# A change to a kernel

A Trainium2 kernel in raw Bass. Each change is traced through the code before it is run; then its result is given, and at the end why.

## The inputs

From the reference program:

~~~python
kernel_name = 'mk_flamingo_gated_d2_seqx_r8_606c4e'
~~~

The reference program's inputs, by name, type and shape:

~~~text
x: float32 [128, 64, 128]
ctx_1024: float32 [128, 64, 128]
mask_1x1xSxS2_ff0: float32 [1, 1, 64, 64]
mask_BxS2_bk1: bool [128, 64]
g_xattn: float32 [2]
g_ffn: float32 [2]
L0_xattn_Wq: float32 [128, 128]
L0_xattn_bq: float32 [128]
L0_xattn_Wk: float32 [128, 128]
L0_xattn_bk: float32 [128]
L0_xattn_Wv: float32 [128, 128]
L0_xattn_bv: float32 [128]
L0_xattn_Wo: float32 [128, 128]
L0_xattn_bo: float32 [128]
L0_ffn_router_w: float32 [8, 128]
L0_ffn_w_fc: float32 [8, 128, 512]
L0_ffn_b_fc: float32 [8, 512]
L0_ffn_w_proj: float32 [8, 512, 128]
L0_ffn_b_proj: float32 [8, 128]
L1_xattn_Wq: float32 [128, 128]
L1_xattn_bq: float32 [128]
L1_xattn_Wk: float32 [128, 128]
L1_xattn_bk: float32 [128]
L1_xattn_Wv: float32 [128, 128]
L1_xattn_bv: float32 [128]
L1_ffn_W1: float32 [512, 128]
L1_ffn_b1: float32 [512]
L1_ffn_W2: float32 [128, 512]
L1_ffn_b2: float32 [128]
~~~

## The kernel

This version passes the check below. Parts that the changes do not touch are left out, as marked.

~~~python
from contextlib import ExitStack
import concourse.bass as bass
from concourse import mybir
ALU = mybir.AluOpType
ACT = mybir.ActivationFunctionType
AX_X = mybir.AxisListType.X
F32 = mybir.dt.float32
F32R = mybir.dt.float32r
BF16 = mybir.dt.bfloat16
U8 = mybir.dt.uint8
U32 = mybir.dt.uint32
P = 128
BATCH, SEQ, DM = 128, 64, 128
NTOK = BATCH * SEQ
TILES = NTOK // P
QUAD = 4
SUPERS = TILES // QUAD
ST = QUAD * P
HEADS, DH = 16, 8
GROUPS = HEADS // 2
VW = 9
# ... lines 22 to 29 stand in the diff
    wq, wk, wv, wo, bq, bk, bv, bo, mask, ctx_in = (
        g["layer0"][n] for n in ("wq", "wk", "wv", "wo", "bq", "bk", "bv", "bo", "mask", "ctx_in"))
    qk_in, w_in, loaded, x_in = (g["layer0"][n] for n in ("qk_in", "w_in", "loaded", "x_in"))
    scales = g["layer0"]["scales"]
# ... lines 34 to 172 stand in the diff
                    if later(t - 2, 2):
# ... lines 174 to 302 stand in the diff
                    if t == first:
                        dve.wait_ge(x_in[n], 16)
                    dve.bn_stats(stats[:, t], x_sb[:, t]).then_inc(scales["stats_out"], 1)
            scales_on_dve(dve, g, scales, 1, slice(FIRST, TILES))
            dve.wait_ge(scales["done"], 2)
            dve.wait_ge(consts, 8)
        def step(s, u):
            for j in range(QUAD):
                t = s * QUAD + j
                if there(t - 3, TILES):
# ... lines 313 to 381 stand in the diff
        step(s, s % 2)
    with eng.Fori(0, (SUPERS - peeled - 2) // 2) as i:
        step(i * 2 + peeled, 0)
        step(i * 2 + peeled + 1, 1)
    for s in range(SUPERS - 2, SUPERS + 2):
        step(s, s % 2)
def there(n, count):
    return not isinstance(n, int) or 0 <= n < count
def later(n, least):
    return not isinstance(n, int) or n >= least
def row(x, tile):
    return x[:, bass.ds(tile, 1), :].rearrange("p a c -> p (a c)")
def layer1_attention(nc, ctx, d, g, sb, sem):
    x_sb, ident, tg = g["x_sb"], g["ident"], g["tanh_gates"]
    stats, mean, rstd = g["stats"], g["mean"], g["rstd"]
    scales = g["gather"]["scales"]
    early = g["layer1"]
    wq, bq, mask_u8, keys_t, vals = (early[n] for n in ("wq", "bq", "mask_u8", "keys_t", "vals"))
    w_in, m_in, k_in, v_in = (early[n] for n in ("w_in", "m_in", "k_in", "v_in"))
    term_k, term_q, terms = (early[n] for n in ("term_k", "term_q", "terms"))
    xn = sb("c_xn", [P, QUAD, DM], F32)
    xn_t = sb("c_xn_t", [P, ST], F32)
    q = sb("c_q", [P, ST], F32)
    ntop = sb("c_ntop", [P, 2, QUAD], F32)
    probs = sb("c_probs", [P, 2, QUAD, P], F32)
    rsum = sb("c_rsum", [P, 2, QUAD], F32)
    gain = sb("c_gain", [P, 2, QUAD], F32)
    probs_t = sb("c_probs_t", [P, QUAD, P], F32)
    def bank(name):
        return ctx.enter_context(nc.psum_tensor(name, [P, QUAD, P], F32))
    ps_x, ps_q, ps_pt = (bank(f"c_ps_{n}") for n in ("x", "q", "pt"))
    ps_s, ps_o = ([bank(f"c_ps_{n}{u}") for u in range(2)] for n in "so")
    held, mask_ready = (sem(f"c_{n}") for n in ("held", "mask_ready"))
    x_less, xn_ready, xt_ps, xt_sb = (sem(f"c_{n}") for n in ("x_less", "xn_ready", "xt_ps", "xt_sb"))
    q_ps, q_sb = (sem(f"c_{n}") for n in ("q_ps", "q_sb"))
    s_ps, top_step, top_ready, p_ready = (sem(f"c_{n}") for n in ("s_ps", "top_step", "top_ready", "p_ready"))
    pt_ps, pt_sb, o_ps, gain_step, x_out, stats_out = (
        sem(f"c_{n}") for n in ("pt_ps", "pt_sb", "o_ps", "gain_step", "x_out", "stats_out"))
    def hold(eng):
        eng.sem_inc(held, 1)
    block = ctx.enter_context(nc.Block())
    @block.sync
    def _(sp):
        def step(s, u):
            n = s + 2
            if there(n, SUPERS) and later(n, 1):
                sp.wait_ge(k_in, n * 16)
                hold(sp)
                if later(n, 2):
                    sp.wait_ge(s_ps, n - 1)
                    hold(sp)
                sp.dma_start(keys_t[:, u], g["keys_t"][:, bass.ds(n * ST, ST)]).then_inc(k_in, 16)
            n = s + 1
            if there(n, SUPERS) and later(n, 1):
                sp.wait_ge(v_in, n * 16)
                hold(sp)
                if later(n, 2):
                    sp.wait_ge(o_ps, n - 1)
                    hold(sp)
                sp.dma_start(vals[:, 1 - u], g["values"][:, bass.ds(n * QUAD, QUAD), :]).then_inc(v_in, 16)
        sweep(sp, step)
    @block.gpsimd
    def _(pool):
        def normalise(n):
            if later(n, 1):
                pool.wait_ge(xt_ps, n)
            if isinstance(n, int) and n == FIRST // QUAD:
                pool.wait_ge(scales["done"], 2)
            four = bass.ds(n * QUAD, QUAD)
            pool.tensor_tensor(xn[:], x_sb[:, four, :], mean[:, four].unsqueeze(2).broadcast_to([P, QUAD, DM]),
                               ALU.subtract).then_inc(x_less, 1)
            pool.wait_ge(x_less, n + 1)
            pool.tensor_tensor(xn[:], xn[:], rstd[:, four].unsqueeze(2).broadcast_to([P, QUAD, DM]),
                               ALU.mult).then_inc(xn_ready, 1)
        normalise(0)
        g["gather"]["other_sums"](pool)
        pool.wait_ge(m_in, 16)
        def step(s, u):
            n = s + 2
            if there(n, SUPERS):
                if not isinstance(n, int) or n:
                    normalise(n)
                if later(n, 2):
                    pool.wait_ge(s_ps, n - 1)
                    hold(pool)
                pool.tensor_copy(term_k[0:1, u].rearrange("p t b k -> p (t b k)"),
                                 mask_u8[:, bass.ds(n, 1)].rearrange("p a k -> p (a k)")).then_inc(mask_ready, 1)
        sweep(pool, step)
    @block.scalar
    def _(act):
        act.wait_ge(w_in, 32)
        def step(s, u):
            if there(s - 1, SUPERS):
                act.wait_ge(pt_ps, s)
                if later(s - 1, 1):
                    act.wait_ge(o_ps, s - 1)
                act.activation(probs_t[:], ps_pt[:], ACT.Copy).then_inc(pt_sb, 1)
            if isinstance(s, int) and s == 0:
                scales_on_act(act, scales, 1)
            n = s + 1
            if there(n, SUPERS):
                act.wait_ge(q_ps, n + 1)
                if later(n, 1):
                    act.wait_ge(s_ps, n)
                act.activation(q[:], ps_q[:].rearrange("p a b -> p (a b)"), ACT.Identity, bias=bq[:, 0:1]).then_inc(q_sb, 1)
            if there(s, SUPERS):
                act.wait_ge(top_ready, s + 1)
                for k in range(QUAD):
                    act.activation(probs[:, u, k], ps_s[u][:, k], ACT.Exp, bias=ntop[:, u, k:k + 1],
                                   accum_out=rsum[:, u, k:k + 1]).then_inc(p_ready, 1)
            n = s + 2
            if there(n, SUPERS):
                act.wait_ge(xt_ps, n + 1)
                if later(n, 1):
                    act.wait_ge(q_ps, n)
                act.activation(xn_t[:], ps_x[:].rearrange("p a b -> p (a b)"), ACT.Copy).then_inc(xt_sb, 1)
# ... lines 498 to 500 left out
    def _(pe):
        pe.wait_ge(w_in, 32)
        def step(s, u):
            if there(s - 1, SUPERS):
                pe.wait_ge(p_ready, s * 4)
                if later(s - 1, 1):
                    pe.wait_ge(pt_sb, s - 1)
                for k in range(QUAD):
                    mm = pe.transpose(ps_pt[:, k], probs[:, 1 - u, k], ident[:])
                mm.then_inc(pt_ps, 1)
            n = s + 1
            if there(n, SUPERS):
                pe.wait_ge(xt_sb, n + 1)
                if later(n, 1):
                    pe.wait_ge(q_sb, n)
                pe.matmul(ps_q[:].rearrange("p a b -> p (a b)"), wq[:], xn_t[:], start=True, stop=True)\
                    .then_inc(q_ps, 1)
            if there(s - 1, SUPERS):
                pe.wait_ge(pt_sb, s)
                pe.wait_ge(v_in, s * 16)
                if later(s - 1, 2):
                    pe.wait_ge(x_out, s * 4 - 8)
                for k in range(QUAD):
                    mm = pe.matmul(ps_o[1 - u][:, k], probs_t[:, k], vals[:, 1 - u, k], start=True, stop=True)
                mm.then_inc(o_ps, 1)
            n = s + 2
            if there(n, SUPERS):
                pe.wait_ge(xn_ready, n + 1)
                if later(n, 1):
                    pe.wait_ge(xt_sb, n)
                for k in range(QUAD):
                    mm = pe.transpose(ps_x[:, k], xn[:, k], ident[:])
                mm.then_inc(xt_ps, 1)
            n = s + 1
            if there(n, SUPERS):
                pe.wait_ge(q_sb, n + 1)
                pe.wait_ge(k_in, n * 16 + 16)
                pe.wait_ge(mask_ready, n + 1)
                if later(n, 2):
                    pe.wait_ge(p_ready, n * 4 - 4)
                for k in range(QUAD):
                    tok = slice(P * k, P * k + P)
                    pe.matmul(ps_s[1 - u][:, k], q[:, tok], keys_t[:, 1 - u, tok], start=True, stop=False)
                    mm = pe.matmul(ps_s[1 - u][:, k], term_q[:],
                                   term_k[:, 1 - u, k].rearrange("p b k -> p (b k)"),
                                   start=False, stop=True)
                mm.then_inc(s_ps, 1)
        sweep(pe, step, peeled=4)
    @block.vector
    def _(dve):
        def step(s, u):
            if there(s - 1, SUPERS):
                dve.wait_ge(p_ready, s * 4)
                dve.reciprocal(gain[:, 1 - u], rsum[:, 1 - u]).then_inc(gain_step, 1)
                dve.wait_ge(gain_step, s * 2 - 1)
                dve.tensor_scalar(gain[:, 1 - u], gain[:, 1 - u], tg[:, 1:2], None, ALU.mult).then_inc(gain_step, 1)
            if there(s, SUPERS):
                dve.wait_ge(s_ps, s + 1)
                if later(s, 2):
                    dve.wait_ge(p_ready, s * 4 - 4)
                dve.tensor_reduce(ntop[:, u], ps_s[u][:], AX_X, ALU.max).then_inc(top_step, 1)
                dve.wait_ge(top_step, s + 1)
                dve.tensor_scalar(ntop[:, u], ntop[:, u], -1.0, None, ALU.mult).then_inc(top_ready, 1)
            p = s - 2
            if there(p, SUPERS):
                dve.wait_ge(gain_step, p * 2 + 2)
                dve.wait_ge(o_ps, p + 1)
                for k in range(QUAD):
                    xs = row(x_sb, p * QUAD + k)
                    dve.scalar_tensor_tensor(out=xs, in0=ps_o[u][:, k], scalar=gain[:, u, k:k + 1], in1=xs,
                                             op0=ALU.mult, op1=ALU.add).then_inc(x_out, 1)
                for k in range(QUAD):
                    dve.wait_ge(x_out, p * 4 + 1 + k)
# ... lines 574 to 583 left out
CHUNKS = HID // P
def layer1_ffn(nc, ctx, d, g, sb, sem):
    x_sb, ident, tg = g["x_sb"], g["ident"], g["tanh_gates"]
    mean, rstd = g["mean"], g["rstd"]
# ... lines 588 to 604 left out
        def then(ins, wait=True):
# ... lines 606 to 622 left out
    def bank(name):
        return ctx.enter_context(nc.psum_tensor(name, [P, CHUNKS, P], F32))
    ps_x = bank("d_ps_x")
    ps_h = [bank(f"d_ps_h{n}") for n in range(CHUNKS)]
    ps_y = [bank(f"d_ps_y{n}") for n in range(2)]
# ... lines 628 to 632 left out
     h_scale, x_less, b2_added, t_ready, c_ready, hq_ready, y_ps, x_out, stored) = (sem("d_" + n) for n in names)
    def hold(eng):
        eng.sem_inc(held, 1)
# ... lines 636 to 658 left out
        def step(s, u):
            n = s + 2
            if there(n, SUPERS):
                if later(n, 2):
                    pool.wait_ge(xt_ps, n - 1)
                four = bass.ds(n * QUAD, QUAD)
                pool.tensor_tensor(xq32[:, u], x_sb[:, four, :], mean[:, four].unsqueeze(2).broadcast_to([P, QUAD, DM]),
                                   ALU.subtract).then_inc(x_less, 1)
                pool.wait_ge(x_less, n + 1)
                pool.tensor_tensor(xq32[:, u], xq32[:, u], rstd[:, four].unsqueeze(2).broadcast_to([P, QUAD, DM]),
                                   ALU.mult).then_inc(n_ready, 1)
                pool.tensor_tensor(x_sb[:, four, :], x_sb[:, four, :], b2[:].unsqueeze(1).broadcast_to([P, QUAD, DM]),
                                   ALU.add).then_inc(b2_added, 1)
# ... lines 672 to 675 left out
    def _(act):
        act.wait_ge(w_in, 48)
        act.wait_ge(x_scale, 1)
        def step(s, u):
            if there(s + 2, SUPERS):
                n = s + 2
                act.wait_ge(n_ready, n + 1)
                act.activation(xq32[:, u], xq32[:, u], ACT.Identity, scale=qs[0][:, 1:2], bias=qs[0][:, 7:8])\
                    .then_inc(xt_ready, 1)
            if there(s, SUPERS):
                for c in range(CHUNKS):
                    act.wait_ge(h_ps, s * 4 + c + 1)
                    act.activation(hid[:, bass.ds(s, 1), c, :].rearrange("p a t -> p (a t)"),
                                   ps_h[c][:].rearrange("p a b -> p (a b)"), ACT.Gelu,
                                   bias=b1[:, c:c + 1], scale=outscale[:, 0:1]).then_inc(h_sb, 1)
            if there(s + 1, SUPERS):
                n = s + 1
                act.wait_ge(xt_ps, n + 1)
                if later(n, 2):
                    act.wait_ge(h_ps, n * 4 - 4)
                act.activation(xqt[:, 1 - u], ps_x[:].rearrange("p a b -> p (a b)"), ACT.Identity,
                               bias=qs[0][:, 9:10]).then_inc(xt_sb, 1)
# ... lines 698 to 703 left out
    def _(pe):
        pe.wait_ge(w_in, 48)
        def step(s, u):
            if there(s, SUPERS):
                pe.wait_ge(xt_sb, s + 1)
                for c in range(CHUNKS):
                    if later(s, 1):
                        pe.wait_ge(h_sb, s * 4 - 3 + c)
                    pe.matmul(ps_h[c][:].rearrange("p a b -> p (a b)"), wqt[:, 0, c], xqt[:, u],
                              start=True, stop=True).then_inc(h_ps, 1)
            if there(s + 1, SUPERS):
                n = s + 1
                pe.wait_ge(xq_ready, n + 1)
                if later(n, 1):
                    pe.wait_ge(xt_sb, n)
                for k in range(QUAD):
                    mm = pe.transpose(ps_x[:, k], xq32[:, 1 - u, k], ident[:])
                mm.then_inc(xt_ps, 1)
        sweep(pe, step)
        def second(s, u):
# ... lines 724 to 726 left out
            for k in range(QUAD):
                for c in range(CHUNKS):
                    mm = pe.matmul(ps_y[u][:, k], hq[:, u, c, P * k:P * k + P], wqt[:, 1, c],
# ... lines 730 to 737 left out
    def _(dve):
# ... lines 739 to 749 left out
        at = qscale(dve, qs[0], peaks[:, 0:1], peaks[:, 1:2], qstep, 0)
        dve.tensor_scalar(outscale[:, 0:1], wscale[:, 0:1], qs[0][:, 0:1], None, ALU.mult).then_inc(x_scale, 1)
        def step(s, u):
            n = s + 1
            if there(n, SUPERS):
                dve.wait_ge(xt_ready, n + 1)
                dve.tensor_scalar(xq32[:, 1 - u], xq32[:, 1 - u], qs[0][:, 8:9], qs[0][:, 6:7], ALU.max, ALU.min)\
                    .then_inc(xq_ready, 1)
            p = s - 1
            if there(p, SUPERS):
                dve.wait_ge(h_sb, p * 4 + 4)
                h = hid[:, bass.ds(p, 1)].rearrange("p a c t -> p (a c t)")
                for e, op in enumerate((ALU.max, ALU.min)):
                    dve.tensor_reduce(hpeak[:, e, bass.ds(p, 1)], h, AX_X, op).then_inc(hpeak_ready, 1)
# ... lines 764 to 770 left out
        at = qscale(dve, qs[1], hps[:, 0:1], hps[:, 1:2], qstep, at)
# ... lines 772 to 801 left out
EXPERTS = 8
RT = ST
REGION = NTOK + RT
ETILES = (2 * NTOK + EXPERTS * (RT - 1)) // RT
RW = DM + 4
SPARE = ETILES - 2 * NTOK // RT
PADDED = EXPERTS + SPARE
def mixture(nc, ctx, d, g, sb, sem):
# ... lines 810 to 815 left out
    g["keys_t"] = nc.dram_tensor("m_keys_t", (P, NTOK), F32, kind="Internal").ap()
# ... lines 817 to 821 left out
def route(nc, ctx, d, g, sem, tokens_to, wall, ball, tables, ends):
    x_sb, ident, tg, mean, rstd = g["x_sb"], g["ident"], g["tanh_gates"], g["mean"], g["rstd"]
    def sb(name, shape, dt):
        return ctx.enter_context(nc.sbuf_tensor(name, shape, dt))
    CT = 2 * QUAD
    NCH = TILES // CT
    rows = sb("r_rows", [P, TILES, 2, RW], F32)
    xn = sb("r_xn", [P, 2, CT, DM], F32)
    xn_t = sb("r_xn_t", [P, 2, QUAD, P], F32)
# ... lines 831 to 838 left out
    top = sb("r_top", [P, 2, CT], F32)
# ... lines 840 to 843 left out
    before = sb("r_before", [P, P], BF16)
    ones = sb("r_ones", [P, P], BF16)
# ... lines 846 to 850 left out
    count = sb("r_count", [P, EXPERTS], F32)
# ... lines 852 to 860 left out
    wk, wv = (sb(f"r_w{n}", [P, DM], F32) for n in "kv")
    bk = sb("r_bk", [P, 1], F32)
    bv = sb("r_bv", [P, DM], F32)
    ctx_in = sb("r_ctx_in", [P, 2, QUAD, DM], F32)
    ctx_t = sb("r_ctx_t", [P, ST], F32)
# ... lines 866 to 882 left out
     ctx_ready, ct_ps, ct_sb, k_ps, k_sb, v_ps, v_raw, v_sb, kv_out) = (sem("r_" + n) for n in names)
    raw_in = [sem(f"r_raw_in{u}") for u in range(2)]
    def hold(eng):
        eng.sem_inc(held, 1)
    def padding(eng, n, first):
        for columns, src in ((slice(0, DM), zeros[:].unsqueeze(1).broadcast_to([P, RT // P, DM])),
                             (slice(DM, RW), pad[:, n])):
# ... lines 890 to 902 left out
    with nc.Block() as block:
# ... lines 904 to 1100 left out
        def _(dve):
            STEPS = 31
# ... lines 1103 to 1214 left out
def experts(nc, ctx, d, g, sem, tokens_to, results, wall, ball, tables):
    ident = g["ident"]
    def sb(name, shape, dt):
        return ctx.enter_context(nc.sbuf_tensor(name, shape, dt))
# ... lines 1219 to 1229 left out
    to = sb("e_to", [P, 2, NR], U32)
    to_all = sb("e_to_all", [P, ETILES, NR], U32)
    weight = sb("e_weight", [P, ETILES, NR], F32)
    ps_x = ctx.enter_context(nc.psum_tensor("e_ps_x", [P, NR, P], F32))
    ps_h = [ctx.enter_context(nc.psum_tensor(f"e_ps_h{n}", [P, RT], F32)) for n in range(2)]
    ps_y = [ctx.enter_context(nc.psum_tensor(f"e_ps_y{n}", [P, RT], F32)) for n in range(2)]
    ps_r = ctx.enter_context(nc.psum_tensor("e_ps_r", [P, NR, P], F32))
# ... lines 1237 to 1241 left out
    def hold(eng):
        eng.sem_inc(held, 1)
# ... lines 1244 to 1305 left out
            def step(t, u):
                n = t - 1
                if there(n, ETILES):
                    v = 1 - u
                    pool.wait_ge(meta_ready, n * 2 + 2)
                    if later(n, 2):
                        pool.wait_ge(sent[v], (n - v) * 32)
                    hold(pool)
                    pool.tensor_copy(to[:, v], to_all[:, bass.ds(n, 1)].rearrange("p a r -> p (a r)"))\
                        .then_inc(to_ready, 1)
                    pool.wait_ge(to_ready, n + 1)
                    for r in range(NR):
                        pool.wait_ge(y_sb, n * NR + r + 1)
                        hold(pool)
                        pool.indirect_dma_start(
                            results, bass.IndirectOffsetOnAxis(ap=to[:, v, r:r + 1], axis=0),
                            y[:, v, r], None).then_inc(sent[v], 16)
# ... lines 1323 to 1444 left out
def gather(nc, ctx, d, g, sb, sem):
    x_sb, stats, ident, wscale = g["x_sb"], g["stats"], g["ident"], g["wscale"]
# ... lines 1447 to 1454 left out
    added, summed, x_out = sem("f_added"), sem("f_summed"), sem("f_x_out")
    w_in, consts, wpeak_ready, wpeaks_ready, scaled, w_ready, clamped, wt_ps, wt_sb, wt_out = (
        sem("f_" + n) for n in ("w_in", "consts", "wpeak_ready", "wpeaks_ready", "scaled", "w_ready", "clamped",
                                "wt_ps", "wt_sb", "wt_out"))
    scales = scale_buffers(sb, sem, "mid")
    ps_w = [ctx.enter_context(nc.psum_tensor(f"f_ps_w{n}", [P, CHUNKS, P], F32)) for n in range(2)]
# ... lines 1461 to 1463 left out
        "wq": sb("c_wq", [P, DM], F32), "bq": sb("c_bq", [P, 1], F32),
# ... lines 1465 to 1474 left out
        xs = x_sb[:, first * QUAD:end * QUAD, :].rearrange("p (s t) c -> p s t c", t=QUAD)
# ... lines 1476 to 1574 left out
FIRST = 3 * QUAD
X_LOADS = [(t, t + QUAD) for t in range(0, FIRST, QUAD)] + [(t, t + 13) for t in range(FIRST, TILES, 13)]
def setup(nc, ctx, d, g, sb, sem):
    x_sb, stats, ident, tg = g["x_sb"], g["stats"], g["ident"], g["tanh_gates"]
    w = g["layer0"] = {n: sb(f"a_{n}", [P, DM], F32) for n in ("wq", "wk", "wv", "wo", "bv", "bo")}
    w.update({n: sb(f"a_{n}", [P, 1], F32) for n in ("bq", "bk")})
    w["mask"] = sb("a_mask", [P, SEQ], F32)
    w["ctx_in"] = sb("a_ctx_in", [P, 2, QUAD, DM], F32)
    w.update({n: sem(f"a_{n}") for n in ("qk_in", "w_in", "loaded")})
    x_in = w["x_in"] = [sem(f"x_in{n}") for n in range(len(X_LOADS))]
    scales = w["scales"] = scale_buffers(sb, sem, "first")
    gates_in, ident_step, gates_ready = sem("gates_in"), sem("ident_step"), sem("gates_ready")
    x_view = d["x"].rearrange("(a b) s c -> (b s) a c", b=2)
    ctx_view = d["ctx_1024"].rearrange("(a b) s c -> (b s) a c", b=2)
# ... lines 1589 to 1631 left out
    room.update({n: sem(f"ln_{n}_{name}") for n in ("stats_out", "step", "var_ready", "std_ready", "done")})
    return room
def scales_on_dve(dve, g, room, nth, tiles):
    stats, mean, rstd = (g[n][:, tiles] for n in ("stats", "mean", "rstd"))
    diff, var = room["diff"][:, tiles], room["var"][:, tiles]
    step = room["step"]
    if nth or tiles.stop < TILES:
        dve.wait_ge(room["stats_out"], tiles.stop)
# ... lines 1640 to 1653 left out
def scales_on_act(act, room, nth, tiles=None):
    tiles = tiles or (slice(0, FIRST), slice(FIRST, TILES))[nth]
# ... lines 1656 to 1677 left out
def flamingo(nc, d, stages=None):
    with ExitStack() as whole:
        g = {
            "x_sb": whole.enter_context(nc.sbuf_tensor("x_sb", [P, TILES, DM], F32)),
            "stats": whole.enter_context(nc.sbuf_tensor("stats", [P, TILES, 6], F32)),
            "mean": whole.enter_context(nc.sbuf_tensor("mean", [P, TILES], F32)),
            "rstd": whole.enter_context(nc.sbuf_tensor("rstd", [P, TILES], F32)),
            "ext": whole.enter_context(nc.sbuf_tensor("ext", [P, 2, TILES], F32)),
            "wscale": whole.enter_context(nc.sbuf_tensor("wscale", [P, 2], F32)),
            "uid": 0,
            "ident": whole.enter_context(nc.sbuf_tensor("ident", [P, P], F32)),
# ... lines 1689 to 1692 left out
                def sb(name, shape, dt):
                    return shared.enter_context(nc.sbuf_tensor(name, shape, dt))
                def sem(name):
                    group_sems.append(nc.alloc_semaphore(name=name))
                    return group_sems[-1]
# ... lines 1698 to 1723 left out
~~~

## The check

Each version is built for the chip and then run in the instruction-level simulator with its race detector on. The run must end, and the outputs must be finite and agree with the reference within bounds. A version can fail by a data race, a semaphore race, a deadlock, NaN or inf, wrong values, a read of memory that it has not written, or a refusal by the build. The simulator fills memory that was never written with NaN and refuses most reads of bytes that still belong to an earlier tile. The race detector takes semaphore waits and drains, with what follows from them, as order. Queue order serves between TensorE's matmuls and transposes, except in the row-tile case below; on another engine it does not order a compute instruction's write after an earlier compute instruction's read, whatever the distance. It also counts as data races, when nothing orders them, two engines on one PSUM bank and 32-partition quadrant, reads included; two matmuls from different row tiles of one tiling mode into one bank and quadrant; and two Pool instructions in which different Q7 cores both read or both write the same 16 partitions, the cores being counted from each operand's start partition. A wait on an engine's compute instruction covers its earlier compute instructions. Most reads of SBUF or PSUM bytes last written under another tensor's name are refused, padding included.

## Change 1, to the kernel above

~~~diff
--- before.py
+++ after.py
@@ -22,8 +22,7 @@
 VB = 2 * GROUPS * VW
 FMAX = 3.4028234663852886e38
 LN_EPS = 1e-5
-Q_SLOTS = (0, 0, 1, 1, 0, 2, 1, 2)
-K_SLOTS = (0, 1, 0, 1, 2, 0, 2, 1)
+BANDS = 4
 def layer0_attention(nc, ctx, d, g, sb, sem):
     x_sb = g["x_sb"]
     ident, tg = g["ident"], g["tanh_gates"]
@@ -34,139 +33,112 @@
     stats, mean, rstd = g["stats"], g["mean"], g["rstd"]
     xn = sb("a_xn", [P, QUAD, DM], F32)
     xn_t = sb("a_xn_t", [P, ST], F32)
-    ctx_t = sb("a_ctx_t", [P, 2, ST // SEQ, 2, SEQ], F32)
-    qk = sb("a_qk", [P, 2, 2, ST], F32)
-    parts = sb("a_parts", [P, 2, 2, 3, ST], BF16)
-    stack = sb("a_stack", [P, 2, 2, GROUPS, ST], BF16)
-    VALL = QUAD * 2 * VB
-    vals = [sb(f"a_vals{u}", [P, VALL + SEQ], F32) for u in range(2)]
-    probs = sb("a_probs", [P, 4, GROUPS, 2, SEQ], F32)
+    ctx_t = sb("a_ctx_t", [P, ST], F32)
+    q_t = sb("a_q_t", [P, 2, ST], F32)
+    spread = sb("a_spread", [P, 2, QUAD, ST], F32)
+    own = sb("a_own", [P, QUAD], F32)
+    own_bk = sb("a_own_bk", [P, QUAD], F32)
+    vals = [sb(f"a_vals{u}", [P, QUAD, 2, VB], F32) for u in range(2)]
+    probs = sb("a_probs", [P, 4, HEADS, SEQ], F32)
     top = sb("a_top", [P, 4, HEADS], F32)
     probs_t = sb("a_probs_t", [P, 2, GROUPS, P], F32)
     rsum = sb("a_rsum", [P, HEADS], F32)
     heads = sb("a_heads", [P, HEADS, DH], F32)
     heads_t = sb("a_heads_t", [P, P], F32)
-    parked = nc.dram_tensor("a_parked", (2, 2, 3, P, ST), BF16, kind="Internal").ap()
-    ps_s = [ctx.enter_context(nc.psum_tensor(f"a_ps_s{j}", [P, GROUPS, SEQ], F32)) for j in range(2)]
+    ps_s = ctx.enter_context(nc.psum_tensor("a_ps_s", [P, BANDS, 2, QUAD, SEQ], F32))
     ps_pt = [ctx.enter_context(nc.psum_tensor(f"a_ps_pt{j}", [P, 4, P], F32)) for j in range(2)]
-    ps_1 = [ctx.enter_context(nc.psum_tensor(f"a_ps_1{j}", [P, ST], F32)) for j in range(2)]
-    ps_o = ctx.enter_context(nc.psum_tensor("a_ps_o", [P, 2, 256], F32))
-    ps_y = ctx.enter_context(nc.psum_tensor("a_ps_y", [P, 4, P], F32))
+    ps_1 = ctx.enter_context(nc.psum_tensor("a_ps_1", [P, QUAD, P], F32))
+    ps_o = ctx.enter_context(nc.psum_tensor("a_ps_o", [P, 512], F32))
     held = sem("a_held")
-    consts = sem("a_consts")
+    consts, own_set = sem("a_consts"), sem("a_own_set")
     xn_ready = sem("a_xn_ready")
     bo_added = sem("a_bo_added")
     xt_ps, ct_ps = sem("a_xt_ps"), sem("a_ct_ps")
     xt_sb, ct_sb = sem("a_xt_sb"), sem("a_ct_sb")
-    q_ps, k_ps, qk_sb = sem("a_q_ps"), sem("a_k_ps"), sem("a_qk_sb")
-    hi_cut, hi_off, mid_cut, split = (sem(f"a_{n}") for n in ("hi_cut", "hi_off", "mid_cut", "split"))
-    parts_parked = sem("a_parts_parked")
-    stacked = sem("a_stacked")
+    q_ps, k_ps, q_sb, k_sb = sem("a_q_ps"), sem("a_k_ps"), sem("a_q_sb"), sem("a_k_sb")
     v_ps, v_sb = sem("a_v_ps"), sem("a_v_sb")
     s_ps, s_sb = sem("a_s_ps"), sem("a_s_sb")
-    top_ready, shifted, p_ready = sem("a_top_ready"), sem("a_shifted"), sem("a_p_ready")
+    top_ready, shifted = sem("a_top_ready"), sem("a_shifted")
     pt_ps, pt_sb = sem("a_pt_ps"), sem("a_pt_sb")
     o_ps, rsum_ready, o_sb = sem("a_o_ps"), sem("a_rsum_ready"), sem("a_o_sb")
     ot_ps, ot_sb = sem("a_ot_ps"), sem("a_ot_sb")
     y_ps, x_out, stats_out = sem("a_y_ps"), sem("a_x_out"), sem("a_stats_out")
     ctx_view = d["ctx_1024"].rearrange("(a b) s c -> (b s) a c", b=2)
     def sweep(eng, step, before_first=None):
-        for s in range(-3, 1):
+        for s in range(-1, 2):
             if s == 0 and before_first:
                 before_first()
             step(s, s % 2)
         with eng.Fori(0, (SUPERS - 4) // 2) as i:
-            step(i * 2 + 1, 1)
             step(i * 2 + 2, 0)
-        for s in range(SUPERS - 3, SUPERS + 1):
+            step(i * 2 + 3, 1)
+        for s in range(SUPERS - 2, SUPERS + 1):
             step(s, s % 2)
     def hold(eng):
         eng.sem_inc(held, 1)
-    def known(n):
-        return isinstance(n, int)
-    def there(n, count):
-        return not known(n) or 0 <= n < count
-    def later(n, least):
-        return not known(n) or n >= least
     block = ctx.enter_context(nc.Block())
     @block.sync
     def _(sp):
         def step(s, u):
-            nxt = s + 3
+            nxt = s + 2
             if there(nxt, SUPERS) and later(nxt, 1):
                 sp.wait_ge(loaded, nxt * 16)
                 hold(sp)
                 if later(nxt, 2):
                     sp.wait_ge(ct_ps, nxt - 1)
                     hold(sp)
-                sp.dma_start(ctx_in[:, 1 - u], ctx_view[:, bass.ds(nxt * QUAD, QUAD), :]).then_inc(loaded, 16)
-            nxt = s + 1
-            if there(nxt, SUPERS):
-                if later(nxt, 1):
-                    sp.wait_ge(stacked, nxt * 512)
-                    hold(sp)
-                if later(nxt, 2):
-                    sp.wait_ge(s_ps, (nxt - 1) * QUAD)
-                    hold(sp)
-                sp.wait_ge(parts_parked, nxt * 16 + 16)
-                hold(sp)
-                for x in range(2):
-                    for slot, part in enumerate((Q_SLOTS, K_SLOTS)[x]):
-                        rows = parked[1 - u, x, part].rearrange("(g j e) t -> j e g t", g=GROUPS, j=2)
-                        for j in range(2):
-                            sp.dma_start(stack[64 * j + DH * slot:64 * j + DH * slot + DH, 1 - u, x], rows[j])\
-                              .then_inc(stacked, 16)
-            nxt = s + 2
-            if there(nxt, SUPERS):
-                sp.wait_ge(split, nxt + 1)
-                hold(sp)
-                if later(nxt, 2):
-                    sp.wait_ge(stacked, nxt * 512 - 512)
-                    hold(sp)
-                sp.dma_start(parked[u].rearrange("x r p t -> p x r t"), parts[:, u]).then_inc(parts_parked, 16)
+                sp.dma_start(ctx_in[:, u], ctx_view[:, bass.ds(nxt * QUAD, QUAD), :]).then_inc(loaded, 16)
         sweep(sp, step)
     @block.gpsimd
     def _(pool):
+        def normalize(n):
+            for k in range(QUAD):
+                tile = n * QUAD + k
+                pool.tensor_scalar(xn[:, k, :], row(x_sb, tile), mean[:, bass.ds(tile, 1)], rstd[:, bass.ds(tile, 1)],
+                                   ALU.subtract, ALU.mult).then_inc(xn_ready, 1)
+        def add_bias(n):
+            xs = x_sb[:, bass.ds(n * QUAD, QUAD), :]
+            pool.tensor_tensor(xs, xs, bo[:].unsqueeze(1).broadcast_to([P, QUAD, DM]), ALU.add).then_inc(bo_added, 1)
+        pool.wait_ge(scales["done"], 1)
+        normalize(0)
         for u in range(2):
             pool.memset(vals[u][:], 0.0).then_inc(consts, 1)
         pool.wait_ge(consts, 2)
         for u in range(2):
-            for j in range(2):
-                ones = vals[u][64 * j:64 * j + 64, 0:VALL].rearrange("p (n w) -> p n w", w=2 * VW)
-                pool.memset(ones[:, :, VW * j + DH], 1.0).then_inc(consts, 1)
-        pool.wait_ge(consts, 6)
+            for r in range(2):
+                ones = vals[u][SEQ * r:SEQ * r + SEQ].rearrange("p t b (g w) -> p (t b g) w", w=2 * VW)
+                pool.memset(ones[:, :, VW * r + DH], 1.0).then_inc(consts, 1)
         pool.wait_ge(w_in, 16 * 6)
         pool.tensor_scalar(mask[:], mask[:], FMAX, None, ALU.mult).then_inc(consts, 1)
         pool.tensor_scalar(bo[:], bo[:], tg[:, 0:1], None, ALU.mult).then_inc(consts, 1)
         pool.wait_ge(consts, 8)
+        add_bias(0)
         def step(s, u):
-            if there(s + 1, SUPERS):
-                n = s + 1
-                pool.wait_ge(xn_ready, n * QUAD + QUAD)
-                xs = x_sb[:, bass.ds(n * QUAD, QUAD), :]
-                pool.tensor_tensor(xs, xs, bo[:].unsqueeze(1).broadcast_to([P, QUAD, DM]), ALU.add)\
-                    .then_inc(bo_added, 1)
             n = s + 2
             for j in range(QUAD):
                 t = s * QUAD + j
-                if j == 2 and there(n, SUPERS):
-                    pool.wait_ge(hi_cut, n * 2 + 2)
-                    pool.tensor_tensor(qk[:, u], qk[:, u], parts[:, u, :, 0, :], ALU.subtract).then_inc(hi_off, 1)
-                if j == 3 and there(n, SUPERS):
-                    pool.wait_ge(mid_cut, n + 1)
-                    pool.tensor_tensor(parts[:, u, :, 2, :], qk[:, u], parts[:, u, :, 1, :],
-                                       ALU.subtract).then_inc(split, 1)
                 if there(t, TILES):
                     pool.wait_ge(top_ready, t + 1)
-                    p = probs[:, j].rearrange("p g j k -> p (g j) k")
-                    pool.tensor_tensor(p, p, top[:, j].unsqueeze(2).broadcast_to([P, HEADS, SEQ]),
+                    pool.tensor_tensor(probs[:, j], probs[:, j], top[:, j].unsqueeze(2).broadcast_to([P, HEADS, SEQ]),
                                        ALU.subtract).then_inc(shifted, 1)
+                if j == 1 and there(n, SUPERS):
+                    pool.wait_ge(xt_ps, n)
+                    if later(n, 3):
+                        pool.wait_ge(scales["done"], 2)
+                    normalize(n)
+                    add_bias(n)
         sweep(pool, step)
     @block.scalar
     def _(act):
         act.wait_ge(qk_in, 64)
+        act.activation(bq[:], bq[:], ACT.Copy, scale=DH ** -0.5).then_inc(own_set, 1)
+        act.wait_ge(own_set, 3)
         def step(s, u):
-            n = s + 2
+            n = s + 1
+            def spread_keys(heads_of):
+                for k in heads_of:
+                    act.activation(spread[:, 1 - u, k], ps_1[:].rearrange("p a b -> p (a b)"), ACT.Identity,
+                                   bias=own_bk[:, k:k + 1], scale=own[:, k:k + 1]).then_inc(k_sb, 1)
             for j in range(QUAD):
                 t = s * QUAD + j
                 if there(t - 2, TILES):
@@ -174,129 +146,131 @@
                         act.wait_ge(o_ps, t - 3)
                     for h in range(2):
                         act.wait_ge(pt_ps, t * 2 - 3 + h)
-                        act.activation(probs_t[:, j % 2, 4 * h:4 * h + 4, :], ps_pt[h][:], ACT.Copy)\
-                            .then_inc(pt_sb, 1)
-                if there(n, SUPERS) and j == 3:
-                    act.wait_ge(hi_off, n + 1)
-                    act.activation(parts[:, u, :, 1, :], qk[:, u], ACT.Copy).then_inc(mid_cut, 1)
-                if there(t - 1, TILES):
-                    act.wait_ge(shifted, t)
-                    act.activation(probs[:, (j + 3) % 4], probs[:, (j + 3) % 4], ACT.Exp).then_inc(p_ready, 1)
+                        act.activation(probs_t[:, j % 2, 4 * h:4 * h + 4, :], ps_pt[h][:], ACT.Exp).then_inc(pt_sb, 1)
+                if there(n, SUPERS) and j == 0:
+                    act.wait_ge(xt_ps, n + 1)
+                    act.activation(xn_t[:], ps_pt[0][:].rearrange("p a b -> p (a b)"), ACT.Copy).then_inc(xt_sb, 1)
+                    act.wait_ge(ct_ps, n + 1)
+                    act.activation(ctx_t[:], ps_1[:].rearrange("p a b -> p (a b)"), ACT.Copy).then_inc(ct_sb, 1)
+                if there(n, SUPERS) and j == 1:
+                    if later(n, 2):
+                        act.wait_ge(s_ps, n * 2 - 2)
+                    act.wait_ge(q_ps, n + 1)
+                    act.activation(q_t[:, 1 - u], ps_pt[0][:].rearrange("p a b -> p (a b)"), ACT.Identity,
+                                   bias=bq[:, 0:1], scale=DH ** -0.5).then_inc(q_sb, 1)
                 if there(t - 3, TILES):
                     act.wait_ge(ot_ps, t - 2)
-                    act.activation(heads_t[:], ps_y[:, 0, :], ACT.Copy).then_inc(ot_sb, 1)
-                if there(n, SUPERS) and j == 0:
-                    act.wait_ge(xt_ps, n + 1)
-                    act.activation(xn_t[:], ps_1[0][:], ACT.Copy).then_inc(xt_sb, 1)
-                    act.wait_ge(ct_ps, n + 1)
-                    if later(n, 2):
-                        act.wait_ge(v_ps, n * 2 - 2)
-                    act.activation(ctx_t[:, u], ps_1[1][:].rearrange("p (b k) -> p b k", k=SEQ).unsqueeze(2)
-                                   .broadcast_to([P, ST // SEQ, 2, SEQ]), ACT.Copy).then_inc(ct_sb, 1)
+                    act.activation(heads_t[:], ps_pt[1][:, 0, :], ACT.Copy).then_inc(ot_sb, 1)
                 if there(n, SUPERS) and j == 1:
-                    if later(n, 2):
-                        act.wait_ge(split, n - 1)
-                        act.wait_ge(parts_parked, n * 16 - 16)
-                    for x, ps, bias in ((0, q_ps, bq), (1, k_ps, bk)):
-                        act.wait_ge(ps, n + 1)
-                        act.activation(qk[:, u, x], ps_1[x][:], ACT.Identity, bias=bias[:, 0:1]).then_inc(qk_sb, 1)
-                        act.activation(parts[:, u, x, 0], ps_1[x][:], ACT.Identity, bias=bias[:, 0:1])\
-                            .then_inc(hi_cut, 1)
+                    act.wait_ge(k_ps, n + 1)
+                    spread_keys((0, 1))
+                if there(n, SUPERS) and j == 2:
+                    spread_keys((2, 3))
         sweep(act, step, lambda: scales_on_act(act, scales, 1))
     @block.tensor
     def _(pe):
         pe.wait_ge(qk_in, 64)
+        def scores(j, u):
+            for t in range(2):
+                for i in range(BANDS):
+                    for b in range(2):
+                        at = slice(P * (j + t) + SEQ * b, P * (j + t) + SEQ * b + SEQ)
+                        rows = slice(32 * i, 32 * i + 32)
+                        mm = pe.matmul(ps_s[SEQ * b:SEQ * b + SEQ, i, t], q_t[rows, u, at], spread[rows, u, :, at],
+                                       start=True, stop=True)
+            return mm
         def step(s, u):
-            n, nv = s + 2, s + 1
+            n = s + 1
             for j in range(QUAD):
                 t = s * QUAD + j
                 if there(t - 2, TILES):
-                    pe.wait_ge(p_ready, t - 1)
+                    pe.wait_ge(shifted, t - 1)
                     for h in range(2):
                         if later(t - 2, 1):
                             pe.wait_ge(pt_sb, t * 2 - 5 + h)
+                        if h == 0 and there(n, SUPERS) and j == 1:
+                            pe.wait_ge(xt_sb, n + 1)
+                        if h == 0 and there(n, SUPERS) and j == 2:
+                            pe.wait_ge(q_sb, n + 1)
+                        if h == 1 and there(t - 4, TILES):
+                            pe.wait_ge(x_out, t - 3)
                         for k in range(4):
                             mm = pe.transpose(ps_pt[h][:, k, :],
-                                              probs[:, (j + 2) % 4, 4 * h + k].rearrange("p j k -> p (j k)"),
-                                              ident[:])
+                                              probs[:, (j + 2) % 4, 8 * h + 2 * k:8 * h + 2 * k + 2]
+                                              .rearrange("p j k -> p (j k)"), ident[:])
                         mm.then_inc(pt_ps, 1)
-                if there(t, TILES):
+                if there(t, TILES) and j % 2 == 0:
                     if j == 0:
-                        pe.wait_ge(stacked, (s + 1) * 512)
-                    if later(t, 1):
-                        pe.wait_ge(s_sb, t * 2)
+                        pe.wait_ge(q_sb, s + 1)
+                        pe.wait_ge(k_sb, s * 4 + 4)
+                    if later(t, 2):
+                        pe.wait_ge(s_sb, t)
                     hold(pe)
-                    for gr in range(GROUPS):
-                        for h in range(2):
-                            for b in range(2):
-                                at = slice(P * j + SEQ * b, P * j + SEQ * b + SEQ)
-                                rows = slice(64 * h, 64 * h + 64)
-                                mm = pe.matmul(ps_s[h][SEQ * b:SEQ * b + SEQ, gr, :],
-                                               stack[rows, u, 0, gr, at], stack[rows, u, 1, gr, at],
-                                               start=True, stop=True)
-                    mm.then_inc(s_ps, 1)
-                if there(t - 3, TILES):
-                    if later(t - 3, 1):
-                        pe.wait_ge(x_out, t - 3)
-                    pe.wait_ge(o_sb, t * 2 - 4)
-                    pe.transpose(ps_y[:, 0, :], heads[:].rearrange("p h e -> p (h e)"), ident[:])\
-                        .then_inc(ot_ps, 1)
+                    scores(j, u).then_inc(s_ps, 1)
                 if there(n, SUPERS) and j == 0:
                     pe.wait_ge(xn_ready, n * QUAD + QUAD)
-                    if later(n, 2):
-                        pe.wait_ge(v_sb, n * 4 - 4)
+                    if there(t - 2, TILES):
+                        pe.wait_ge(pt_sb, t * 2 - 3)
                     elif n == 1:
-                        pe.wait_ge(hi_cut, 2)
+                        pe.wait_ge(q_sb, 1)
                     for k in range(QUAD):
-                        mm = pe.transpose(ps_1[0][:, P * k:P * k + P], xn[:, k, :], ident[:])
+                        mm = pe.transpose(ps_pt[0][:, k], xn[:, k, :], ident[:])
                     mm.then_inc(xt_ps, 1)
                     pe.wait_ge(loaded, n * 16 + 16)
+                    if later(n, 1):
+                        pe.wait_ge(v_sb, n * 4)
                     for k in range(QUAD):
-                        mm = pe.transpose(ps_1[1][:, P * k:P * k + P], ctx_in[:, u, k, :], ident[:])
+                        mm = pe.transpose(ps_1[:, k], ctx_in[:, 1 - u, k, :], ident[:])
                     mm.then_inc(ct_ps, 1)
                 if there(n, SUPERS) and j == 1:
                     pe.wait_ge(xt_sb, n + 1)
-                    pe.matmul(ps_1[0][:], wq[:], xn_t[:], start=True, stop=True).then_inc(q_ps, 1)
+                    if there(t - 2, TILES):
+                        pe.wait_ge(pt_sb, t * 2 - 3)
+                    pe.matmul(ps_pt[0][:].rearrange("p a b -> p (a b)"), wq[:], xn_t[:], start=True, stop=True)\
+                        .then_inc(q_ps, 1)
                     pe.wait_ge(ct_sb, n + 1)
-                    pe.matmul(ps_1[1][:], wk[:], ctx_t[:, u, :, 0, :], start=True, stop=True).then_inc(k_ps, 1)
-                if there(nv, SUPERS) and j == 2:
-                    if not later(nv, 1):
+                    pe.matmul(ps_1[:].rearrange("p a b -> p (a b)"), wk[:], ctx_t[:], start=True, stop=True)\
+                        .then_inc(k_ps, 1)
+                if there(t - 3, TILES):
+                    if there(t - 2, TILES):
+                        pe.wait_ge(pt_sb, t * 2 - 2)
+                    else:
+                        pe.wait_ge(x_out, t - 3)
+                    pe.wait_ge(o_sb, t - 2)
+                    pe.transpose(ps_pt[1][:, 0, :], heads[:].rearrange("p h e -> p (h e)"), ident[:])\
+                        .then_inc(ot_ps, 1)
+                if there(n, SUPERS) and j == 3:
+                    if not later(n, 1):
                         pe.wait_ge(w_in, 16 * 6)
-                    for h in range(2):
-                        if there(n, SUPERS):
-                            pe.wait_ge(hi_cut, n * 2 + 1 + h)
-                        else:
-                            pe.wait_ge(v_sb, nv * 4)
-                        for b in range(4):
-                            mm = pe.matmul(ps_1[h][:, P * b:P * b + P],
-                                           ctx_t[:, 1 - u, 4 * h + b].rearrange("p a k -> p (a k)"), wv[:],
-                                           start=True, stop=True)
-                        mm.then_inc(v_ps, 1)
+                    pe.wait_ge(k_sb, n * 4 + 4)
+                    for k in range(QUAD):
+                        mm = pe.matmul(ps_1[:, k], ctx_t[:, P * k:P * k + P], wv[:], start=True, stop=True)
+                    mm.then_inc(v_ps, 1)
                 if there(t - 2, TILES):
-                    sv = s if j >= 2 else s - 1
-                    pe.wait_ge(v_sb, (sv + 1) * 4)
+                    sv, uv = (s, u) if j >= 2 else (s - 1, 1 - u)
+                    pe.wait_ge(v_sb, sv * 4 + 4)
                     if later(t - 2, 1):
-                        pe.wait_ge(o_sb, t * 2 - 4)
-                    v0 = 2 * VB * ((j + 2) % 4)
-                    vv = vals[u if j >= 2 else 1 - u]
+                        pe.wait_ge(o_sb, t - 2)
+                    pe.wait_ge(pt_sb, t * 2 - 2)
+                    hold(pe)
                     for gr in range(GROUPS):
-                        if gr % 4 == 0:
-                            pe.wait_ge(pt_sb, t * 2 - 3 + gr // 4)
-                        c = v0 + 2 * VW * gr
-                        rhs = vv[:, c:c + 2 * VB].rearrange("p (b w) -> p b w", b=2)[:, :, 0:SEQ] if \
-                            c + 2 * VB <= VALL + SEQ else None
-                        if rhs is None:
-                            rhs = vv[:, c - 2 * VB + VB + SEQ:c + VB + SEQ].rearrange(
-                                "p (b w) -> p b w", b=2)[:, :, VB - SEQ:VB]
-                        mm = pe.matmul(ps_o[:, :, 2 * VW * gr:2 * VW * gr + SEQ], probs_t[:, j % 2, gr, :],
-                                       rhs, start=True, stop=True)
+                        for b in range(2):
+                            cols = slice(2 * VW * gr, 2 * VW * gr + 2 * VW)
+                            mm = pe.matmul(ps_o[SEQ * b:SEQ * b + SEQ, cols],
+                                           probs_t[:, j % 2, gr, SEQ * b:SEQ * b + SEQ],
+                                           vals[uv][:, (j + 2) % 4, b, cols], start=True, stop=True)
                     mm.then_inc(o_ps, 1)
                 if there(t - 3, TILES):
                     pe.wait_ge(ot_sb, t - 2)
-                    pe.matmul(ps_y[:, 1, :], heads_t[:], wo[:], start=True, stop=True).then_inc(y_ps, 1)
+                    pe.matmul(ps_pt[1][:, 1, :], heads_t[:], wo[:], start=True, stop=True).then_inc(y_ps, 1)
         sweep(pe, step)
     @block.vector
     def _(dve):
+        dve.tensor_reduce(own[:], ident[:].rearrange("p (i k e) -> p k i e", i=BANDS, k=QUAD), mybir.AxisListType.XY,
+                          ALU.add).then_inc(own_set, 1)
+        dve.wait_ge(qk_in, 64)
+        dve.wait_ge(own_set, 1)
+        dve.tensor_scalar(own_bk[:], own[:], bk[:, 0:1], None, ALU.mult).then_inc(own_set, 1)
         def other_scales():
             for n, (first, end) in enumerate(X_LOADS):
                 for t in range(max(first, FIRST), end):
@@ -313,69 +287,45 @@
                     dve.wait_ge(o_ps, t - 2)
                     if later(t - 3, 1):
                         dve.wait_ge(ot_ps, t - 3)
-                    for b in range(2):
-                        o = ps_o[SEQ * b:SEQ * b + SEQ, b, 0:VB].rearrange("p (h w) -> p h w", w=VW)
-                        dve.reciprocal(rsum[SEQ * b:SEQ * b + SEQ, :], o[:, :, DH]).then_inc(rsum_ready, 1)
-                    for b in range(2):
-                        rows = slice(SEQ * b, SEQ * b + SEQ)
-                        o = ps_o[rows, b, 0:VB].rearrange("p (h w) -> p h w", w=VW)
-                        dve.wait_ge(rsum_ready, t * 2 - 5 + b)
-                        dve.tensor_tensor(heads[rows], o[:, :, 0:DH],
-                                          rsum[rows, :].unsqueeze(2).broadcast_to([SEQ, HEADS, DH]),
-                                          ALU.mult).then_inc(o_sb, 1)
+                    o = ps_o[:, 0:VB].rearrange("p (h w) -> p h w", w=VW)
+                    dve.reciprocal(rsum[:], o[:, :, DH]).then_inc(rsum_ready, 1)
+                    dve.wait_ge(rsum_ready, t - 2)
+                    dve.tensor_tensor(heads[:], o[:, :, 0:DH], rsum[:].unsqueeze(2).broadcast_to([P, HEADS, DH]),
+                                      ALU.mult).then_inc(o_sb, 1)
                 if there(t - 4, TILES):
                     dve.wait_ge(y_ps, t - 3)
                     if j == 0:
                         dve.wait_ge(bo_added, s)
-                    xs = x_sb[:, bass.ds(t - 4, 1), :].rearrange("p a c -> p (a c)")
-                    dve.scalar_tensor_tensor(out=xs, in0=ps_y[:, 1, :], scalar=tg[:, 0:1], in1=xs,
-                                             op0=ALU.mult, op1=ALU.add).then_inc(x_out, 1)
+                    dve.scalar_tensor_tensor(out=row(x_sb, t - 4), in0=ps_pt[1][:, 1, :], scalar=tg[:, 0:1],
+                                             in1=row(x_sb, t - 4), op0=ALU.mult, op1=ALU.add).then_inc(x_out, 1)
                     if j % 2:
                         for k in range(2):
                             dve.wait_ge(x_out, t - 4 + k)
-                            tile = t - 5 + k
-                            xs = x_sb[:, bass.ds(tile, 1), :].rearrange("p a c -> p (a c)")
-                            dve.bn_stats(stats[:, bass.ds(tile, 1), :].rearrange("p a c -> p (a c)"), xs)\
-                                .then_inc(stats_out, 1)
-                n = s + 3
-                if there(n, SUPERS) and j == 1:
-                    if later(n, 1):
-                        dve.wait_ge(xt_ps, n)
-                    for k in range(QUAD):
-                        tile = n * QUAD + k
-                        xs = x_sb[:, bass.ds(tile, 1), :].rearrange("p a c -> p (a c)")
-                        dve.tensor_scalar(xn[:, k, :], xs, mean[:, bass.ds(tile, 1)], rstd[:, bass.ds(tile, 1)],
-                                          ALU.subtract, ALU.mult).then_inc(xn_ready, 1)
-                nv = s + 1
-                if there(nv, SUPERS) and j == 3:
-                    if not later(nv, 1):
+                            dve.bn_stats(row(stats, t - 5 + k), row(x_sb, t - 5 + k)).then_inc(stats_out, 1)
+                if there(s, SUPERS) and j == 0:
+                    if not later(s, 1):
                         dve.wait_ge(consts, 6)
                         dve.wait_ge(w_in, 16 * 6)
-                    for h in range(2):
-                        dve.wait_ge(v_ps, nv * 2 + h + 1)
-                        if later(nv, 2):
-                            dve.wait_ge(o_ps, (nv - 1) * QUAD)
+                    dve.wait_ge(v_ps, s + 1)
+                    if later(s, 2):
+                        dve.wait_ge(o_ps, (s - 1) * QUAD)
+                    for b in range(2):
                         for r in range(2):
-                            rows = slice(64 * r, 64 * r + 64)
-                            out = vals[1 - u][rows, 4 * VB * h:4 * VB * h + 4 * VB].rearrange(
-                                "p (n g w) -> p n g w", n=4, g=GROUPS)[:, :, :, VW * r:VW * r + DH]
-                            src = ps_1[h][rows, :].rearrange("p (n g w) -> p n g w", n=4, g=GROUPS)
-                            bias = bv[rows, :].rearrange("p (g w) -> p g w", g=GROUPS)
-                            dve.tensor_tensor(out, src[:, :, :, DH * r:DH * r + DH],
-                                              bias[:, :, DH * r:DH * r + DH].unsqueeze(1)
-                                              .broadcast_to([64, 4, GROUPS, DH]), ALU.add).then_inc(v_sb, 1)
+                            src = ps_1[SEQ * b:SEQ * b + SEQ].rearrange("p t (g r e) -> p t g r e", r=2, e=DH)
+                            bias = bv[SEQ * b:SEQ * b + SEQ].rearrange("p (g r e) -> p g r e", r=2, e=DH)
+                            out = vals[u][SEQ * r:SEQ * r + SEQ, :, b].rearrange("p t (g w) -> p t g w", w=2 * VW)
+                            dve.tensor_tensor(out[:, :, :, VW * r:VW * r + DH], src[:, :, :, r],
+                                              bias[:, :, r].unsqueeze(1).broadcast_to([SEQ, QUAD, GROUPS, DH]),
+                                              ALU.add).then_inc(v_sb, 1)
                 if there(t, TILES):
-                    dve.wait_ge(s_ps, t + 1)
+                    dve.wait_ge(s_ps, s * 2 + j // 2 + 1)
                     if later(t, 4):
                         dve.wait_ge(pt_ps, t * 2 - 6)
-                    for h in range(2):
-                        dve.scalar_tensor_tensor(
-                            out=probs[:, j, :, h, :], in0=ps_s[h][:], scalar=DH ** -0.5,
-                            in1=mask[:].unsqueeze(1).broadcast_to([P, GROUPS, SEQ]),
-                            op0=ALU.mult, op1=ALU.subtract).then_inc(s_sb, 1)
-                    dve.wait_ge(s_sb, t * 2 + 2)
-                    dve.tensor_reduce(top[:, j], probs[:, j].rearrange("p g j k -> p (g j) k"),
-                                      AX_X, ALU.max).then_inc(top_ready, 1)
+                    dve.tensor_tensor(probs[:, j].rearrange("p (i k) q -> p i k q", i=BANDS), ps_s[:, :, j % 2],
+                                      mask[:].unsqueeze(1).unsqueeze(1).broadcast_to([P, BANDS, QUAD, SEQ]),
+                                      ALU.subtract).then_inc(s_sb, 1)
+                    dve.wait_ge(s_sb, t + 1)
+                    dve.tensor_reduce(top[:, j], probs[:, j], AX_X, ALU.max).then_inc(top_ready, 1)
         sweep(dve, step, other_scales)
 def sweep(eng, step, peeled=2):
     for s in range(-2, peeled):
~~~

### Trace

1. Hunks in order.
 - Constants: `Q_SLOTS`/`K_SLOTS` go, `BANDS = 4` comes.
 - Buffers: `stack`, `parts`, `parked` go; `q_t`, `spread`, `own`, `own_bk` come; `vals` becomes [P,4,2,144]; `ps_s` becomes one tensor of [P,4,2,4,64], `ps_1` one bank, `ps_y` moves into `ps_pt[1]`.
 - `sweep`: peeled s = -1..1, loop from 2, tail from 14.
 - SP: loads `ctx_in[:, u]` at s+2.
 - Pool: normalise, memsets, shift, bias.
 - ACT: `own_set`, exp at `ps_pt` evacuation, `spread_keys`.
 - PE: `scores`, shared `ps_pt`/`ps_1`.
 - DVE: `own`, full-width reciprocal, v split, mask subtract.

2. Sweep coverage. SUPERS = 16. Python trips are -1, 0, 1; the loop has (16-4)//2 = 6 trips giving 2..13; the tail is 14, 15, 16. All steps appear once with parity u = s % 2. -1 % 2 = 1, so at s=-1, u=1 and 1-u=0 serves n=0.

3. PSUM space. `ps_s` per partition is 4*2*4*64*4 = 8192 B, 4 banks; `ps_pt` 2, `ps_1` 1, `ps_o` 1: 8 banks exactly. Band i fills 512 fp32, one bank, with halves t=0 and t=1.

4. Scores. `q_t[rows, u, at]` has K=32, M=64; `spread[rows, u, :, at]` gives N = 4*64 = 256. Output `ps_s[64b:64b+64, i, t]` has 256 columns inside bank i. Row tile 32i goes only to bank i, so two row tiles never share a bank. Head index is i*4+k with 8 channels each, and band i holds channels 32i..32i+31, so this matches. `own[p,k]` sums ident over `(i k e)`, output order k, with i and e reduced by XY: 1 where p belongs to k. Spread = k*own + bk*own. Right. Are fp32 matmuls with row start 96 legal? Partition starts 0/32/64/96 are listed as allowed tile positions. M=64 output at column 64 with K=32 is a 32x64 tile; the Trainium skill does not exclude that size.

5. Semaphore `own_set`. DVE increments first (own), then `own_bk`; ACT increments by scaling bq. DVE waits `own_set >= 1` after its first increment. ACT's increment also reaches 1: ACT waits only `qk_in` 64 and then does `act.activation(bq[:], ...).then_inc(own_set, 1)`. So `dve.wait_ge(own_set, 1)` can be met by ACT's increment before DVE's `tensor_reduce` has completed. DVE then reads `own` in `tensor_scalar(own_bk, own, ...)` with nothing ordering it after the reduce. Is there another order? DVE's `wait_ge(qk_in, 64)` stands between, but a DMA count says nothing about the reduce. The Trainium skill's VectorE page says a same-engine read-after-write without a semaphore can be stale. Does the race detector count DVE queue order for RAW? The check's text says another engine's queue "does not order a write after an earlier read"; "takes semaphore waits and drains ... as order". So the read after write on `own` lacks order as well. The wait itself can be met by different increments, which is the shape of a semaphore race.

6. Test of that suspicion: could ACT's increment be ordered after the DVE one? ACT's lines before it are `act.wait_ge(qk_in, 64)` only. Whether the setup block orders ident is not the point; nothing in ACT waits on DVE. In the pre-change code no such mixture existed. The final `act.wait_ge(own_set, 3)` is a full count. The mix stands open: two engines increment `own_set` while DVE waits for 1 of 3. With qk_in arriving by DMA, the reduce of 128 elements probably ends first, but the detector judges order rather than time.

7. `consts`, for comparison: all on Pool. Memsets 2, wait 2, four ones memsets to 6, then `wait_ge(w_in, 96)`, mask 7, bo 8, wait 8. DVE waits `consts >= 6`. All come from one engine in order, so 6 covers the memsets. The mask itself: DVE's mask read needs 7; at s=0 DVE reads `mask` at t=0 after v split, with only `consts` 6. Its other link: mask subtract waits `s_ps`, which follows PE, k_sb, q_sb, xn_ready n=0; normalize(0) precedes the mask scaling. At s=-1 no Pool result after mask is waited for by PE: `xn_ready 4` was before.

8. Closing or following that question: DVE in step 0, j=0, t=0: `dve.wait_ge(s_ps, 1)`. PE's `scores` waits q_sb 1, k_sb 4. ACT waits xt_ps, ct_ps, q_ps, k_ps, own_set; none comes from Pool after normalize(0). `v_ps` 1 follows k_sb 4 and `w_in` 96. `other_scales`, run before s=0, is only partly printed; it ends in a `scales_on_dve` for nth=1 and its next printed line is `dve.wait_ge(consts, 8)`, before step 0. That covers mask and bo. This one closes.

9. `ctx_in`: SP at s=-1 writes `ctx_in[:, 1]` for n=1; PE at s=0 reads `1-u` = 1. SP s=0 writes slot 0 for n=2 after ct_ps 1. Matches.

10. `ps_pt[0]` use at n=1 (s=0): j=0 transposes wait `q_sb 1`; no tile t-2 exists. j=1 q matmul waits xt_sb 2. j=2 heads transpose waits q_sb 2. At s=2, j=0: wait pt_sb t*2-3 = 13, tile 6's half 0. Sound. `ps_pt[1]`, t=4, j=0: h=1 waits x_out 1, freeing y of tile 0; DVE at t=4 does STT of t-4 and needs y_ps 1, issued at t=3. No cycle.

11. `ps_1`: v matmul at j=3 waits k_sb n*4+4; DVE reads it at s=n; next ct transpose at j=0 of s=n for n+1 waits v_sb (n+1)*4. PE order at s=1, j=0: scores wait s_sb 4 (tile 3 done). DVE at s=1 j=0 waits v_ps 2, issued at s=0 j=3, but vv for tiles 2, 3 was used earlier. No cycle.

12. Pool `normalize(n)` at n=1: j=1 of s=-1, waits xt_ps 1, given at PE s=-1 j=0. For n=3, s=1, scales["done"] 2 holds. `add_bias` reads and rewrites x_sb right after normalize with no wait. That is a write after an earlier read on the Pool queue, `xn` reads of `row(x_sb, tile)` by four tensor_scalars. The check states that queue order off TensorE does not order such a write. For n=0, `consts` 8 waits on later Pool instructions and covers it; for n=1 none stands between `normalize(n)` and `add_bias(n)`. The previous code waited `xn_ready, n*QUAD+QUAD` before the bias add; that wait is gone.

13. Ranking. Step 12's write-after-read is reached at s=-1, and is certain to be unordered: the same bytes of `x_sb` for super 1 are read by the scalar ops and written by the add with no `xn_ready` wait. Step 5's `own_set` is met in DVE's first instructions: ACT's increment waits on the `qk_in` DMAs, and DVE's wait of 1 sits after the same `qk_in` wait, so the two are unordered. It involves two engines' increments of one semaphore and a wait either can meet, on every schedule, and it comes before any Pool step. Forecast: failure, most probably reported as a semaphore race on `own_set`, with a data race on `x_sb` behind it.

Verdict before the run: it fails with a semaphore race (chance of passing: 6 in 100).

### Result

The version failed with a semaphore race.

~~~text
SemaphoreRace: DVE (I-2176) waits for semaphore $120 a_own_set >= 1, which can be met by Activation (I-440) (incremented it to 1) and also by DVE (I-2173) (incremented it to 2): on hardware the wait may pass after either.
~~~

## Trying a fix

Step 5 found it: Activation I-440 scales `bq`, DVE I-2173 and I-2176 make `own` and `own_bk`, and either increment meets `own_set >= 1`. Activation must increment after DVE's two. Step 12's `add_bias(n)` needs an `xn_ready` wait; the dropped `consts` 6 wait separated Pool's half-height memsets from `mask`.

~~~diff
--- before.py
+++ after.py
@@ -109,4 +109,5 @@
                 ones = vals[u][SEQ * r:SEQ * r + SEQ].rearrange("p t b (g w) -> p (t b g) w", w=2 * VW)
                 pool.memset(ones[:, :, VW * r + DH], 1.0).then_inc(consts, 1)
+        pool.wait_ge(consts, 6)
         pool.wait_ge(w_in, 16 * 6)
         pool.tensor_scalar(mask[:], mask[:], FMAX, None, ALU.mult).then_inc(consts, 1)
@@ -127,4 +128,5 @@
                         pool.wait_ge(scales["done"], 2)
                     normalize(n)
+                    pool.wait_ge(xn_ready, n * QUAD + QUAD)
                     add_bias(n)
         sweep(pool, step)
@@ -132,4 +134,5 @@
     def _(act):
         act.wait_ge(qk_in, 64)
+        act.wait_ge(own_set, 2)
         act.activation(bq[:], bq[:], ACT.Copy, scale=DH ** -0.5).then_inc(own_set, 1)
         act.wait_ge(own_set, 3)
~~~

DVE's wait for 1 now counts only its reduce, and Activation adds the third increment after both of DVE's, so no cycle arises. `xn_ready` reaches `n * 4 + 4` from Pool's own four instructions before the bias add. The `consts` wait keeps cores 0 to 3, on partitions 64 to 127 in the memsets, apart from cores 4 to 7 in `mask`. A wrong value or a race in the new shared banks may still be hidden, but their recounted waits hold. Chance of passing: 77 in 100.

The patched version passed the check.

The run confirms that the race on `own_set` is gone and that no other fault shows; the patched version was not run on a chip. The patch cures the fault. It gives up the overlap of the `bq` scaling with DVE's two set-up instructions, and `act.wait_ge(own_set, 1)` would have ordered enough. The waits on `xn_ready` and on `consts` 6 were not tested alone, so the pass does not prove either necessary.

## Why change 1 failed

The deciding rule comes from the message: a wait for 1 that one engine's increment is meant to meet must not be one that another engine's increment, unordered with the first, can also meet. Before the change there was no `own_set`. The full count in `act.wait_ge(own_set, 3)` was sound.

A chip could be harmed. The Trainium skill's page "VectorE: DVE Perf Modes" says that the DRAIN does not make a same-engine read-after-write safe without a semaphore, and `own` is read straight after. A stale `own` would give a wrong key bias.

The trace in hindsight. Step 5 decided it. Step 6's guess, "the reduce of 128 elements probably ends first", is contradicted by the message: Activation's increment came first in the run. Three details are also wrong, without effect on the verdict. Step 8 calls `other_scales` only partly printed and names `dve.wait_ge(consts, 8)` as the next line, but the diff and the kernel together print all of it, and `dve.wait_ge(scales["done"], 2)` stands between. Step 10's "heads transpose" at j=2 into `ps_pt[0]` is the transpose of `probs`; that of `heads` goes to `ps_pt[1]`. Step 11 says the values for tiles 2 and 3 were used earlier, but PE uses them at s=1, j=0 and j=1; they are safe because they lie in `vals[0]`, while DVE then writes `vals[1]`. The counts recompute: 3 increments of `own_set`, `pt_sb` 13 at s=2, 8 PSUM banks.

Step 12's second fault, `add_bias` writing `x_sb` after unawaited `normalize` reads, stands in the failing code by the check's rule, though no run reported it. The patched version does not have it: `pool.wait_ge(xn_ready, n * QUAD + QUAD)` stands before `add_bias(n)`.

The pass settles the doubt over row start 96 for the build and simulator only. Step 7 passed over the removed `pool.wait_ge(consts, 6)`. By the check's rule on Q7 cores, the memsets of `ones` that start at partition 64 and the scaling of `mask` from partition 0 write the same partitions from different cores, with no wait on the memsets between. No run reported this either, and the patched version has that wait again.

To carry over. When a change adds a setup semaphore raised by two engines, check each wait below the full count: if another engine's unordered increment can meet it, it does not prove that the producer has finished.
